# A change to a kernel

A Trainium2 kernel in raw Bass. Each change is traced through the code before it is run; then its result is given, and at the end why.

## The inputs

From the reference program:

~~~python
kernel_name = 'mk_sandwich_d1_jaxref_r4_b61a87'
_drawn_inputs = setup_inputs
def setup_inputs(seed: int=0):
    np.random.seed(seed)
    _w = jnp.asarray
    def _L0_attn_setup():
        import jax, jax.numpy as jnp
        import numpy as np
        N_IN = 256
        KSIZE = 31
        PAD_L = 30
        HEADS = 16
        key = jax.random.key(seed)
        k1, k2 = jax.random.split(key)
        B, T, C = (2, 512, N_IN)
        x = jax.random.normal(k1, (B, T, C), dtype=jnp.float32)
        w_lin = jax.random.normal(k2, (HEADS * KSIZE, C), dtype=jnp.float32) * (1.0 / np.sqrt(C))
        return {'x': x, 'w_lin': w_lin}
    _L0_attn_in = _L0_attn_setup()
    def _L0_ffn_setup():
        import jax, jax.numpy as jnp
        import numpy as np
        HIDDEN = 256
        MOE_FF = 128
        SHARED_FF = 704
        NUM_EXPERTS = 16
        TOP_K = 2
        NORM_TOPK = True
        key = jax.random.key(seed)
        ks = jax.random.split(key, 8)
        s = 0.02
        return {'layer_input': jax.random.normal(ks[0], (1, 512, HIDDEN), dtype=jnp.float32), 'gate_w': jax.random.normal(ks[1], (NUM_EXPERTS, HIDDEN), dtype=jnp.float32) * s, 'w_gate_up': jax.random.normal(ks[2], (NUM_EXPERTS, HIDDEN, 2 * MOE_FF), dtype=jnp.float32) * s, 'w_down': jax.random.normal(ks[3], (NUM_EXPERTS, MOE_FF, HIDDEN), dtype=jnp.float32) * s, 'shared_w_gate': jax.random.normal(ks[4], (SHARED_FF, HIDDEN), dtype=jnp.float32) * s, 'shared_w_up': jax.random.normal(ks[5], (SHARED_FF, HIDDEN), dtype=jnp.float32) * s, 'shared_w_down': jax.random.normal(ks[6], (HIDDEN, SHARED_FF), dtype=jnp.float32) * s, 'shared_gate_w': jax.random.normal(ks[7], (1, HIDDEN), dtype=jnp.float32) * s}
    _L0_ffn_in = _L0_ffn_setup()
    _d = {'L0_attn_x': _L0_attn_in['x'], 'L0_attn_w_lin': _L0_attn_in['w_lin'], 'L0_ffn_gate_w': _L0_ffn_in['gate_w'], 'L0_ffn_w_gate_up': _L0_ffn_in['w_gate_up'], 'L0_ffn_w_down': _L0_ffn_in['w_down'], 'L0_ffn_shared_w_gate': _L0_ffn_in['shared_w_gate'], 'L0_ffn_shared_w_up': _L0_ffn_in['shared_w_up'], 'L0_ffn_shared_w_down': _L0_ffn_in['shared_w_down'], 'L0_ffn_shared_gate_w': _L0_ffn_in['shared_gate_w']}
    _x0 = _d['L0_attn_x']
    _d['L0_attn_x'] = jax.random.normal(jax.random.fold_in(jax.random.key(seed), 1), (4, 2048, 256), dtype=_x0.dtype)
    del _x0
    return _d
def setup_inputs(seed=0):
    import zlib
    import numpy as np
    out = dict(_drawn_inputs(seed))
    spreads = {}
    factors = {}
    for name, (base, spread) in spreads.items():
        noise = np.random.default_rng([zlib.crc32(name.encode()), seed]).standard_normal(out[name].shape)
        drawn = base * np.exp(spread * noise) if base else spread * noise
        out[name] = jnp.asarray(drawn.astype(out[name].dtype))
    for name, factor in factors.items():
        out[name] = (out[name] * factor).astype(out[name].dtype)
    return out
~~~

## The kernel

This version passes the check below. Parts that the changes do not touch are left out, as marked.

~~~python
from contextlib import ExitStack
import concourse.bass as bass
from concourse import mybir
F32 = mybir.dt.float32
F32R = mybir.dt.float32r
BF16 = mybir.dt.bfloat16
U32 = mybir.dt.uint32
I32 = mybir.dt.int32
ALU = mybir.AluOpType
ACT = mybir.ActivationFunctionType
AX = mybir.AxisListType
P = 128
BATCH, SEQ, C = 4, 2048, 256
T = BATCH * SEQ
HEADS, KS, HC = 16, 31, 16
CC = C // P
J = 32
# ... lines 18 to 22 left out
MW = SLOT_C + HS
CB = 8
NCH = NB // CB
NT = T // P
FF, E, MF = 704, 16, 128
FT = 6
FL = FF - (FT - 1) * P
GW = 18
TOPK = 2
NBLK = T * TOPK // P + E - 1
SLOTS = (NBLK + 1) * P
NBK = NBLK + 1
EPS = 1e-5
def wait_apart(eng, passed, sem, value):
    eng.wait_ge(sem, value)
    eng.sem_inc(passed, 1)
def build_program(nc, x, xp, wd, gw, wsh, wdn, we, out):
    first_d = nc.dram_tensor("first_stores", [8, P, 4], F32).ap()
    xn_d = nc.dram_tensor("xn_scratch", [BATCH, NBB + 1, J, C], F32).ap()
    yn_d = nc.dram_tensor("yn_scratch", [NT, P, C], F32).ap()
    ynt_d = nc.dram_tensor("ynt_scratch", [NT, P, CC, P], F32).ap()
# ... lines 44 to 49 stand in the diff
        ident = sb("ident", [P, P])
        ones = sb("ones", [P, P])
        neg_half = sb("neg_half", [P, 4])
        eps = sb("eps", [P, 4])
        logits = sb("logits", [P, NT, GW])
        slots = sb("slots", [P, NT, TOPK], U32)
        share = sb("share", [P, NT, TOPK])
        shgate = sb("shgate", [P, NT])
        ids = sb("ids", [P, NBK], U32)
        block_expert = sb("block_expert", [1, NBK + 12], I32)
        banks = ctx.enter_context(nc.psum_tensor("bank", [P, 8, 512], F32))
        pb = [banks[:, i] for i in range(8)]
        top = TopTwo(nc, logits, sb, ctx.enter_context(nc.semaphore("top_step")))
        low = Area(ctx, nc, "low_parts", 4 * (CC * 2 * FF + FT * C))
        split = [sb("gh", [P, CC, 2 * FF], F32R), low.put("gl", [P, CC, 2 * FF], F32R, 0),
                 sb("dh", [P, FT, C], F32R), low.put("dl", [P, FT, C], F32R, 4 * CC * 2 * FF)]
        raw = low.put("graw", [P, CC, 2 * FF], F32, 0), low.put("draw", [P, FT, C], F32, 4 * CC * 2 * FF)
        sems = {n: ctx.enter_context(nc.semaphore("sh_" + n)) for n in Shared.SEMS}
        rows = Area(ctx, nc, "rows", 3 * 8192)
        turned = (rows.put("yt", [P, 2, 4, CC, P], F32, 0), rows.put("yh", [P, 2, CC, 512], F32R, 8192),
                  rows.put("yl", [P, 2, CC, 512], F32R, 16384))
        sh = Shared(nc, sems, split, turned, ynt_d, shgate, pb)
        attention(nc, x, xp, wd, gw, wsh, wdn, split, raw, rows, sems, turned, sh, xn_d, yn_d, ynt_d, x2_d, ident, ones, neg_half, eps, logits, top, banks, pb)
        work = Area(ctx, nc, "work", 3 * 8192)
        sh.work_in(work)
        yo = work.put("yo", [P, 8, C], F32, 16384)
        so = sb("so", [P, 4, C])
        s_kept = ctx.enter_context(nc.semaphore("kept"))
        x_full = ctx.enter_context(nc.semaphore("e_x_full"))
        yo_out = [ctx.enter_context(nc.semaphore(f"e_yo_out{k}")) for k in range(8)]
        xg_in = [ctx.enter_context(nc.semaphore(f"e_xg_in{k}")) for k in range(8)]
        with ExitStack() as inner:
            parts = Area(inner, nc, "expert_parts", 2 * E * 3 * C * 4)
            eh = parts.put("eh", [P, E, 3 * C], F32R, 0)
            el = parts.put("el", [P, E, 3 * C], F32R, E * 3 * C * 4)
# ... lines 85 to 91 stand in the diff
    def __init__(self, ctx, nc, name, size):
        self.nc, self.start = nc, -(-nc.sbuf_base // 32) * 32
        ctx.enter_context(nc.sbuf_tensor(name, [P, size // 4 + 8], F32))
    def put(self, name, shape, dt, at):
        return self.nc.alloc_sbuf_tensor_at(name, shape, dt, offset=self.start + at)
class TopTwo:
    EARLY = NT - 8
    def __init__(self, nc, logits, sb, s_step):
        self.nc, self.logits, self.s_step, self.steps = nc, logits, s_step, 0
        self.iota = sb("iota_i", [P, E], I32)
        self.rev = sb("rev", [P, E])
        self.best = sb("best", [P, TOPK, NT])
        self.which = sb("which", [P, TOPK, NT])
    def done(self, ve, ins):
        self.steps += 1
        ins.then_inc(self.s_step, 1)
        ve.wait_ge(self.s_step, self.steps)
# ... lines 109 to 111 left out
    def find(self, ve, lo, hi, pick, rest):
# ... lines 113 to 115 left out
        for k in range(TOPK):
# ... lines 117 to 119 left out
            self.done(ve, v.tensor_tensor(pick[:], src, self.over_experts(best, n), ALU.is_equal))
            self.done(ve, v.tensor_tensor(pick[:], pick[:], rv, ALU.mult))
            self.done(ve, v.tensor_reduce(which, pick[:], AX.X, ALU.max))
            if k == 0:
                self.done(ve, v.tensor_tensor(pick[:], rv, self.over_experts(which, n), ALU.is_equal))
                self.done(ve, v.scalar_tensor_tensor(rest[:], pick[:], -3e38, lg, ALU.mult, ALU.add))
# ... lines 126 to 140 left out
def attention(nc, x, xp, wd, gw, wsh, wdn, split, raw, rows, sems, turned, sh, xn_d, yn_d, ynt_d, x2_d, ident, ones, neg_half, eps, logits, top, banks, pb):
# ... lines 142 to 144 left out
    with ExitStack() as ctx:
        def sb(name, shape, dt=F32):
            return ctx.enter_context(nc.sbuf_tensor(name, shape, dt))
        def sem(name):
            return ctx.enter_context(nc.semaphore(name))
# ... lines 150 to 220 left out
        def _(sp):
            def load_x(n):
                sp.wait_ge(s["xn_ok"], n * 2 + 2)
                sp.dma_start(xt[:, n % 2], x_blk[n // NPR, :, bass.ds(n % NPR * 2, 2), :]).then_inc(s[f"x_in{n % 2}"], 16)
# ... lines 225 to 229 left out
            def load_xs(n):
                q = n % 2
                if n == 0:
                    wait_apart(sp, s["sp_passed"], s["padded"], 64)
                    wait_apart(sp, s["sp_passed"], s["places_ok"], PLACES)
# ... lines 235 to 243 left out
            def load_xr(n):
                sp.wait_ge(s["x2_ok"], n * 2 + 2)
                sp.dma_start(xr[:, n % 2], x_nat[bass.ds(n * 2, 2)].rearrange("t p c -> p t c")).then_inc(s[f"xr_in{n % 2}"], 16)
            def store_x2(n):
                sp.wait_ge(s["x2_ok"], n * 2 + 6)
                sp.dma_start(x2_d[bass.ds(n * 2, 2)].rearrange("t p c -> p t c"), x2[:, n % 2]).then_inc(s[f"x2_out{n % 2}"], 16)
            def store_yn(n):
                sp.wait_ge(s["yn_ok"], n * 2 + 6)
                sp.dma_start(yn_d[bass.ds(n * 2, 2)].rearrange("t p c -> p t c"), yn[:, n % 2]).then_inc(s[f"yn_out{n % 2}"], 16)
# ... lines 253 to 281 left out
        def _(po):
# ... lines 283 to 285 left out
            nc.gpsimd.memset(ident[:], 0.0).then_inc(s["consts"], 1)
            po.wait_ge(s["zeros"], 1)
            po.wait_ge(s["consts"], 3)
            nc.gpsimd.affine_select(out=ident[:], in_=ident[:], compare_op=ALU.not_equal, fill=1.0, base=0,
                                    pattern=[[-1, P]], channel_multiplier=1).then_inc(s["ident_ok"], 1)
            def places(i):
                if i == 0:
                    nc.gpsimd.memset(xbd[:, 0], 0.0).then_inc(s["places_ok"], 1)
                if i == 1:
                    nc.gpsimd.memset(xbd[:, 1], 0.0).then_inc(s["places_ok"], 1)
                if i == 2:
                    nc.gpsimd.memset(ones[:], 1.0).then_inc(s["consts"], 1)
                    nc.gpsimd.memset(mask[:], 1.0).then_inc(s["consts"], 1)
                    nc.gpsimd.iota(top.iota[:], pattern=[[-1, E]], base=E, channel_multiplier=0).then_inc(s["consts"], 1)
                    po.wait_ge(s["consts"], 6)
                    po.wait_ge(s["places_ok"], 2)
                if 3 <= i < 3 + HS:
                    k = i - 3
                    part = slice(32 * k, 32 * k + 32)
                    po.wait_ge(s["norm_ok"], i + 4)
                    nc.gpsimd.memset(xbd[part, :, :, SLOT_C + k:SLOT_C + k + 1, :], 1.0).then_inc(s["places_ok"], 1)
                    nc.gpsimd.affine_select(out=mask[part, 0], in_=mask[part, 0], compare_op=ALU.is_ge, fill=0.0, base=-2,
                                            pattern=[[-1, J]], channel_multiplier=1).then_inc(s["places_ok"], 1)
                    nc.gpsimd.affine_select(out=mask[part, 1], in_=mask[part, 1], compare_op=ALU.is_ge, fill=0.0, base=0,
                                            pattern=[[1, J]], channel_multiplier=-1).then_inc(s["places_ok"], 1)
                    po.wait_ge(s["places_ok"], 5 + 4 * k)
                    nc.gpsimd.affine_select(out=mask[part, 1], in_=mask[part, 1], compare_op=ALU.is_ge, fill=0.0, base=J - 2,
                                            pattern=[[-1, J]], channel_multiplier=1).then_inc(s["places_ok"], 1)
                    po.wait_ge(s["places_ok"], 6 + 4 * k)
            def scales(n, q, mv_, rstd_, shift_, k, lo, hi):
                w = hi - lo
                nc.gpsimd.tensor_tensor(rstd_[:, q, lo:hi], mv_[:, q, lo:hi, 1], eps[:, 0:w], ALU.add).then_inc(s[f"var{k}_ok"], 1)
                nc.gpsimd.tensor_tensor(shift_[:, q, lo:hi], zero[:, 0:w], mv_[:, q, lo:hi, 0], ALU.subtract).then_inc(s[f"var{k}_ok"], 1)
                po.wait_ge(s[f"var{k}_ok"], n * 2 + 2)
                nc.gpsimd.tensor_tensor(rstd_[:, q, lo:hi], rstd_[:, q, lo:hi], neg_half[:, 0:w], ALU.pow).then_inc(s[f"dev{k}_ok"], 1)
                po.wait_ge(s[f"dev{k}_ok"], n + 1)
                nc.gpsimd.tensor_tensor(shift_[:, q, lo:hi], shift_[:, q, lo:hi], rstd_[:, q, lo:hi], ALU.mult).then_inc(s[f"norm{k}_ok"], 1)
            def scales1(n):
                po.wait_ge(s["mv_ok"], n * 2 + 2)
                scales(n, n % 2, mv, rstd, shift, "", 0, 2)
            def scales23(h, i):
                if i < NCH:
                    po.wait_ge(s["mv2_ok"], (h * NCH + i) * 2 + 2)
                if i >= 2:
                    po.wait_ge(s["mv3_ok"], (h * NCH + i - 2) * 2 + 2)
                scales(h * (NCH + 2) + i, i % 2, mv2, rstd2, shift2, 2, 0 if i < NCH else 2, 4 if i >= 2 else 2)
            def residual(n):
                q = n % 2
                po.wait_ge(s[f"xr_in{q}"], n // 2 * 16 + 16)
                if n > 1:
                    po.wait_ge(s[f"x2_out{q}"], n // 2 * 16)
                    po.wait_ge(s["yn_ok"], n * 2 + 2)
                for t in range(2):
                    po.wait_ge(s["z_ok"], n * 2 + t + 1)
                    nc.gpsimd.tensor_tensor(x2[:, q, t], av[:, q, t], xr[:, q, t], ALU.add).then_inc(s["x2_ok"], 1)
            def taps_step(h, i):
# ... lines 342 to 344 left out
                if h == 0 and 9 <= i < 13:
                    part = slice((i - 9) % 2 * FF, (i - 9) % 2 * FF + FF)
                    po.wait_ge(s["g_hi"], i - 8)
                    nc.gpsimd.tensor_tensor(gl[:, (i - 9) // 2, part], graw[:, (i - 9) // 2, part],
                                            gh[:, (i - 9) // 2, part].bitcast(F32), ALU.subtract)
                if h == 0 and 13 <= i < 16:
                    po.wait_ge(s["g_hi"], i - 8)
# ... lines 352 to 357 left out
            po.sem_inc(s["x2_ok"], 4)
            flow(taps_step, product_step)
        @block.vector
        def _(ve):
# ... lines 362 to 388 left out
            def masked(n):
# ... lines 390 to 392 left out
                if n == 0:
                    wait_apart(ve, s["ve_passed"], s["places_ok"], PLACES)
                ve.wait_ge(s["pso_full"], n + 1)
                for g in range(NG):
                    nc.vector.tensor_tensor(
                        am[:, q, g],
                        probs[:, bass.ds(i * CB, CB), g, None, :].to_broadcast([P, CB, 2, J]),
                        mask[:, None].to_broadcast([P, CB, 2, J]), ALU.mult).then_inc(s["am_ok"], 1)
            def divided(n):
                q = n % 2
                for t in range(2):
# ... lines 404 to 409 left out
                    nc.vector.tensor_tensor(
# ... lines 411 to 413 left out
                        ALU.mult).then_inc(s["av_ok"], 1)
# ... lines 415 to 446 left out
            ve.wait_ge(s["lg_ok"], top.EARLY + 2)
# ... lines 448 to 539 left out
        def _(pe):
# ... lines 541 to 543 left out
            def turn_x(n):
                if n == NPR:
                    pe.wait_ge(s["av_ok"], (NCH - 1) * 2 + 4)
                for u in range(2):
# ... lines 548 to 550 left out
                    for c in range(CC):
                        ins = nc.tensor.transpose(psx[u][:, c * P:(c + 1) * P], xn[:, n % 2, u, c * P:(c + 1) * P], ident[:])
                    ins.then_inc(s["psx_full"], 1)
            def taps(n):
# ... lines 555 to 557 left out
                for u in range(2):
# ... lines 559 to 562 left out
                    for c in range(CC):
                        if n == 0:
                            pe.wait_ge(s["w_lo"], c + 1)
                        for a, w in ((xth, wh), (xth, wl), (xtl, wh)):
                            ins = nc.tensor.matmul(psl[q][u][:], a[:, q, u, c * P:(c + 1) * P],
# ... lines 568 to 570 left out
                    ins.then_inc(s["psl_full"], 1)
            def turn_e(n):
                for u in range(2):
                    pe.wait_ge(s["exp_ok"], n * 2 + u + 1)
                    for g in range(NG):
                        ins = nc.tensor.transpose(pse[u][:, g * P:(g + 1) * P],
                                                  ew[:, n % 2, u, g].rearrange("p k r -> p (k r)"), ident[:])
                    ins.then_inc(s["pse_full"], 1)
            def products(n, t):
# ... lines 580 to 582 left out
                for g in range(NG):
                    pe.wait_ge(s["am_ok"], n * NG + g + 1)
                    for side in range(2):
                        for b in range(CB // 2):
                            e = t * (CB // 2) + b
                            ins = nc.tensor.matmul(pso[q][t][J * b:J * b + J, g * MW:(g + 1) * MW],
                                                   am[:, q, g, e, side], xbd[:, q, e + side, :, g],
                                                   start=(g == 0 and side == 0), stop=(g == NG - 1 and side == 1),
                                                   skip_group_check=True)
                if t == 1:
                    ins.then_inc(s["pso_full"], 1)
            def turn_yn(n):
                for t in range(2):
# ... lines 596 to 598 left out
                    for c in range(CC):
                        ins = nc.tensor.transpose(psy[t][:, c * P:(c + 1) * P], yn[:, n % 2, t, c * P:(c + 1) * P], ident[:])
                    ins.then_inc(s["psy_full"], 1)
            def router(n):
# ... lines 603 to 605 left out
                for t in range(2):
                    for c in range(CC):
                        ins = nc.tensor.matmul(psy[t][:, 0:GW], ynt[:, n % 2, t, c], gws[:, c, :],
                                               start=(c == 0), stop=(c == CC - 1))
                    ins.then_inc(s["psg_full"], 1)
# ... lines 611 to 614 left out
            def product_step(h, i):
                at(h, i - 6, router)
                at(h, i, lambda n: products(n, 0))
                at(h, i - 5, turn_yn)
                at(h, i, lambda n: products(n, 1))
                if h == 1 and NCH + 2 <= i < NCH + 6:
                    part = i - NCH - 2
                    if part % 2 == 0:
                        pe.wait_ge(s["av_ok"], HALVES * NCH * 2 + part)
# ... lines 624 to 630 stand in the diff
    def __init__(self, nc, sems, split, turned, ynt_d, shgate, pb):
        self.nc, self.ynt_d, self.shgate, self.pb = nc, ynt_d, shgate, pb
        self.gh, self.gl, self.dh, self.dl = split
        self.yt, self.yh, self.yl = turned
        self.s = sems
    def work_in(self, area):
        self.sg = area.put("sg", [P, 2, 512], F32, 0)
        self.hf = area.put("hf", [P, 2, 512], F32, 4096)
        self.hh = area.put("hh", [P, 4, 512], F32R, 8192)
        self.hl = area.put("hl", [P, 4, 512], F32R, 16384)
    @staticmethod
    def size(m):
        return P if m < FT - 1 else FL
    @staticmethod
    def result(n, t):
        bank = 4 if n < FIRST else 4 + 2 * (n % 2)
# ... lines 647 to 649 left out
    def silu(self, act, n, m):
        f, k = self.size(m), m % 2
        act.wait_ge(self.s["gu_full"], n * FT + m + 1)
        self.nc.scalar.activation(self.sg[0:f, k], self.pb[2 * k][0:f, :], ACT.Silu).then_inc(self.s["sg_ok"], 1)
    def inner_high(self, act, n, m):
        f, k, g = self.size(m), m % 2, (m + FT * n) % 4
        act.wait_ge(self.s["hf_ok"], n * FT + m + 1)
        self.nc.scalar.activation(self.hh[0:f, g], self.hf[0:f, k], ACT.Copy).then_inc(self.s["hh_ok"], 1)
    def leave(self, act, n, to):
        act.wait_ge(self.s["dn_full"], n + 1)
        for t in range(4):
            o, done = to(t)
            bank, part = self.result(n, t)
            self.nc.scalar.activation(o, self.pb[bank][:, None, part], ACT.Copy,
# ... lines 664 to 666 left out
    def gated(self, ve, n, m):
        f, k = self.size(m), m % 2
        ve.wait_ge(self.s["sg_ok"], n * FT + m + 1)
        up = self.pb[2 * k + 1][:] if m < FT - 1 else self.pb[2 * k][FL:2 * FL, :]
        self.nc.vector.tensor_tensor(self.hf[0:f, k], self.sg[0:f, k], up, ALU.mult).then_inc(self.s["hf_ok"], 1)
    def inner_low(self, ve, n, m):
        f, k, g = self.size(m), m % 2, (m + FT * n) % 4
        ve.wait_ge(self.s["hh_ok"], n * FT + m + 1)
# ... lines 675 to 677 left out
    def gate_up(self, pe, n, m, halves=(0, 1)):
# ... lines 679 to 681 left out
        if n * FT + m > 1:
            pe.wait_ge(self.s["hf_ok"], n * FT + m - 1)
        for half in halves if m < FT - 1 else (0,):
            col = (2 * m + half) * P
            j = 0
            for c in range(CC):
                for w, y in ((self.gh, self.yh), (self.gh, self.yl), (self.gl, self.yh)):
                    ins = self.nc.tensor.matmul(self.pb[2 * k + half][:], w[:, c, col:col + P], y[:, n % 2, c, :],
                                                start=(j == 0), stop=(j == 5))
                    j += 1
        if 1 in halves:
            ins.then_inc(self.s["gu_full"], 1)
    def down(self, pe, n, m):
        g = (m + FT * n) % 4
        pe.wait_ge(self.s["hl_ok"], n * FT + m + 1)
        terms = ((self.hh, self.dh), (self.hh, self.dl), (self.hl, self.dh))
        if m == FT - 1:
            terms = terms[0:2]
        for t in range(4):
            bank, part = self.result(n, t)
            o = self.pb[bank][:, part]
            for j, (a, w) in enumerate(terms):
                ins = self.nc.tensor.matmul(o, a[:, g, t * P:(t + 1) * P], w[:, m, :],
                                            start=(m == 0 and t % 2 == 0 and j == 0), stop=(m == FT - 1 and j == 1),
                                            skip_group_check=True)
        if m == FT - 1:
            ins.then_inc(self.s["dn_full"], 1)
    def products(self, pe, lo, hi, between):
# ... lines 710 to 712 left out
        for n in range(lo, hi):
            for m in range(FT):
                if m + 2 < FT:
                    self.gate_up(pe, n, m + 2)
                elif n + 1 < hi:
                    self.gate_up(pe, n + 1, m + 2 - FT)
# ... lines 719 to 726 left out
                            yh[:, n % 2].bitcast(F32).rearrange("p c (t n) -> p t c n", t=4),
                            ALU.subtract).then_inc(sems["yl_ok"], 1)
def load_turned(eng, sems, yt, ynt_d, n):
    if n > 1:
        eng.wait_ge(sems["yl_ok"], n - 1)
    eng.dma_start(yt[:, n % 2], ynt_d[n * 4:n * 4 + 4].rearrange("t p c n -> p t c n")).then_inc(sems[f"yt_in{n % 2}"], 16)
# ... lines 733 to 747 stand in the diff
    with ExitStack() as ctx:
        def sb(name, shape, dt=F32):
            return ctx.enter_context(nc.sbuf_tensor(name, shape, dt))
# ... lines 751 to 761 stand in the diff
        edge = sb("edge", [P, E + 1])
        cnt = sb("cnt", [P, E])
        nblk = sb("nblk", [P, E])
        cblk = sb("cblk", [P, E])
        base = sb("base", [P, E])
        slot_f = sb("slot_f", [P, TOPK, NT])
        row_f = sb("row_f", [P, TOPK, NT])
        blk_f = sb("blk_f", [P, TOPK, NT])
# ... lines 770 to 772 left out
        def by_tile(name, at, dt=F32):
            return parts.put(name, [P, NT, E], dt, at)
        def by_expert(name, at):
            return parts.put(name, [P, E, NT], F32, at)
        hot = [by_tile(f"hot{k}", half_l + 4096 * k) for k in range(TOPK)]
        cs, ones_l, upto = by_expert("cs", half_l + 8192), by_expert("ones_l", half_l + 12288), by_expert("upto", half_l + 16384)
        pos = by_tile("pos", half_l + 20480)
        both = by_tile("both", half_h, F32R)
        at = by_tile("at", half_h + 4096)
        below = parts.put("below", [P, P], F32, half_h + 8192)
        below_r = parts.put("below_r", [P, P], F32R, half_h + 8704)
# ... lines 784 to 793 stand in the diff
            def load_expert(e):
                if e > 1:
                    sp.wait_ge(s["e_lo"], e - 1)
                sp.dma_start(eraw[:, e % 2:e % 2 + 1], we[e:e + 1].rearrange("e p w -> p e w")).then_inc(s[f"e_in{e % 2}"], 16)
            for n in range(FIRST):
                for m in range(FT):
                    k = n * FT + m
                    if m == 1:
                        load_turned(sp, sems, turned[0], ynt_d, n + 2)
                    if m == 3 and n > 0:
                        sp.wait_ge(s["so_ok"], n * 4)
                        sp.dma_start(sh_d[n * 4 - 4:n * 4].rearrange("t p c -> p t c"), so[:]).then_inc(s_kept, 16)
                    if k in LOAD_AT:
                        load_expert(LOAD_AT[k])
            sp.wait_ge(s["so_ok"], FIRST * 4)
            sp.dma_start(sh_d[FIRST * 4 - 4:FIRST * 4].rearrange("t p c -> p t c"), so[:]).then_inc(s_kept, 16)
        @block.gpsimd
        def _(po):
            nc.gpsimd.iota(blk_i[:], pattern=[[P, NBT]], base=0, channel_multiplier=1).then_inc(s["iota_ok"], 1)
            nc.gpsimd.memset(below[:], 1.0).then_inc(s["below_ok"], 1)
            nc.gpsimd.memset(ones_l[:], 1.0).then_inc(s["iota_ok"], 1)
# ... lines 815 to 832 stand in the diff
        def _(act):
            act.preload_act_table(ACT.Silu)
            nc.scalar.activation(ones_r[:], ones[:], ACT.Copy)
            act.wait_ge(s["below_ok"], 2)
            nc.scalar.activation(below_r[:], below[:], ACT.Copy).then_inc(s["below_ok"], 1)
            def exponents():
# ... lines 839 to 843 left out
            def leave(n):
                if n > 0:
                    act.wait_ge(s_kept, n * 16)
                sh.leave(act, n, lambda t: (so[:, t:t + 1], s["so_ok"]))
            for n in range(FIRST):
                for m in range(FT):
                    k = n * FT + m
# ... lines 851 to 858 left out
                    if k in COPY_AT:
                        e = COPY_AT[k]
                        act.wait_ge(s[f"e_in{e % 2}"], e // 2 * 16 + 16)
                        nc.scalar.activation(eh[:, e:e + 1], eraw[:, e % 2:e % 2 + 1], ACT.Copy).then_inc(s["e_hi"], 1)
        def leave_last(act):
            act.wait_ge(s_kept, (FIRST - 1) * 16)
            sh.leave(act, FIRST - 1, lambda t: (so[:, t:t + 1], s["so_ok"]))
        @block.vector
        def _(ve):
            v = nc.vector
            def done(ins):
                top.done(ve, ins)
# ... lines 871 to 873 left out
            def chosen():
# ... lines 875 to 877 left out
                v.tensor_tensor(both[:], hot[0][:], hot[1][:], ALU.add).then_inc(s["both_ok"], 1)
            def weights():
                ve.wait_ge(s["exp_ok"], 2)
                done(v.tensor_scalar(den[:], gap[:], -1.0, -1.0, ALU.mult, ALU.add))
                done(v.reciprocal(share[:, :, 0], den[:]))
                done(v.tensor_tensor(share[:, :, 1], gap[:], share[:, :, 0], ALU.mult))
                done(v.tensor_scalar(zs[:], zs[:], -1.0, -1.0, ALU.mult, ALU.add))
                done(v.reciprocal(shgate[:], zs[:]))
            def counts():
                half = NT // 2
                ve.wait_ge(s["sums_ok"], 2)
                ve.wait_ge(s["iota_ok"], 4)
                done(v.tensor_copy(cs[:, :, 0:half], pb[6][:].rearrange("p (t e) -> p e t", e=E)))
                v.tensor_copy(cs[:, :, half:NT], pb[7][:].rearrange("p (t e) -> p e t", e=E)).then_inc(s["cs_ok"], 1)
                ve.wait_ge(s["cs_ok"], 1)
                done(v.tensor_tensor_scan(upto[:].rearrange("p e t -> p (e t)"), ones_l[:].rearrange("p e t -> p (e t)"),
                                          cs[:].rearrange("p e t -> p (e t)"), 0.0, ALU.mult, ALU.add))
            def bases():
                done(v.memset(edge[:, 0:1], 0.0))
                done(v.tensor_copy(edge[:, 1:E + 1], upto[:, :, NT - 1]))
                done(v.tensor_tensor(cnt[:], edge[:, 1:E + 1], edge[:, 0:E], ALU.subtract))
                done(v.tensor_scalar(nblk[:], cnt[:], 1.0 / P, (P - 1.0) / (2 * P), ALU.mult, ALU.add))
                done(v.tensor_scalar(nblk[:], nblk[:], 8388608.0, 8388608.0, ALU.add, ALU.subtract))
                done(v.tensor_tensor_scan(cblk[:], ones_l[:, 0, 0:E], nblk[:], 0.0, ALU.mult, ALU.add))
                done(v.tensor_tensor(base[:], cblk[:], nblk[:], ALU.subtract))
                done(v.scalar_tensor_tensor(base[:], base[:], float(P), edge[:, 0:E], ALU.mult, ALU.subtract))
            def before():
                done(v.tensor_tensor(upto[:], upto[:], cs[:], ALU.subtract))
                done(v.tensor_tensor(upto[:], upto[:], base[:, :, None].to_broadcast([P, E, NT]), ALU.add))
            def places():
                half = NT // 2
                ve.wait_ge(s["sums_ok"], 4)
                for k in range(2):
                    done(v.tensor_tensor(pos[:, half * k:half * k + half], pb[6 + k][:].rearrange("p (t e) -> p t e", e=E),
                                         upto[:, :, half * k:half * k + half].rearrange("p e t -> p t e"), ALU.add))
            def slots_of(k):
                done(v.tensor_tensor(at[:], hot[k][:], pos[:], ALU.mult))
                done(v.tensor_reduce(slot_f[:, k], at[:], AX.X, ALU.add))
                done(v.tensor_copy(slots[:, :, k], slot_f[:, k]))
# ... lines 917 to 925 stand in the diff
                done(v.tensor_tensor(passed[:], cblk[:, None, :].to_broadcast([P, NBT, E]),
# ... lines 927 to 944 stand in the diff
                for m in range(FT):
                    k = n * FT + m
# ... lines 947 to 959 stand in the diff
                    if k == 1:
                        chosen()
                    if k == 3:
                        counts()
                    if k == 4:
                        bases()
# ... lines 966 to 971 left out
                        slots_of(0)
                    if k == 8:
                        slots_of(1)
                    if k == 9:
                        rows_and_blocks()
                        block_columns()
# ... lines 978 to 1001 stand in the diff
                    pe.wait_ge(s["below_ok"], 3)
                    pe.wait_ge(s["both_ok"], 1)
                    sums(ones_r)
                if k == 4:
                    pe.wait_ge(s["cs_ok"], 1)
                    sums(below_r)
                if k == 11:
                    pe.wait_ge(s["bcol_ok"], 1)
# ... lines 1010 to 1017 stand in the diff
                    pe.sem_inc(x_full, 8)
                    pe.wait_ge(sems["hf_ok"], FIRST * FT - 1)
                    for b in range(2):
                        pe.wait_ge(xg_in[b], 16)
                        for c in range(CC):
                            ins = nc.tensor.transpose(pb[b][:, c * P:(c + 1) * P], xg[:, b, c * P:(c + 1) * P], ident[:])
                        ins.then_inc(x_full, 1)
            sh.products(pe, 0, FIRST, between)
        return leave_last
def experts(nc, block, sh, leave_last, sems, eh, el, xg, xg_in, x_full, yo, yo_out, s_kept, ids, first_d, yn_d, yg_d, ident, ones, block_expert, pb):
    with ExitStack() as ctx:
        def sb(name, shape, dt=F32):
            return ctx.enter_context(nc.sbuf_tensor(name, shape, dt))
        def sem(name):
            return ctx.enter_context(nc.semaphore(name))
# ... lines 1033 to 1040 left out
        names = "xh_ok xl_ok gu_full sg_ok hm_ok ht_full hh_ok hl_ok y_full yo_ok".split()
        s = {n: sem("e_" + n) for n in names}
        s["x_full"] = x_full
        px, pg, ph, py = pb[0:2], pb[2:4], pb[4:6], pb[6:8]
        AHEAD = R - 2
        FROM = 2
        TO = FROM + (NBK - AHEAD - FROM) // R * R
        def steps(eng, step, first=0):
# ... lines 1049 to 1053 left out
            for n in range(TO, NBK + 2):
# ... lines 1055 to 1057 left out
        def parts(n, r, *work):
# ... lines 1059 to 1062 left out
        def _(sp):
# ... lines 1064 to 1067 left out
            for k in range(R):
                sp.dma_start(first_d[k], ones[:, 0:4]).then_inc(yo_out[k], 16)
            steps(sp, lambda n, r: parts(n, r, (-2, store)))
            for k in range(R):
                sp.wait_ge(yo_out[k], 16 + NBK // R * 16)
        @block.gpsimd
        def _(po):
            po.wait_ge(sems["e_lo"], E)
            for b in range(R // 2, NBK):
                if b >= R:
                    po.wait_ge(s["x_full"], b + 1)
                gather_rows(nc, rows(b % R), yn_d, ids, b).then_inc(xg_in[b % R], 16)
        @block.tensor
        def _(pe):
            def turn_x(b, r):
                pe.wait_ge(xg_in[r], (b - r) * (16 // R) + 16)
                for c in range(CC):
                    ins = nc.tensor.transpose(px[r % 2][:, c * P:(c + 1) * P], rows(r)[:, c * P:(c + 1) * P], ident[:])
                ins.then_inc(s["x_full"], 1)
# ... lines 1087 to 1091 left out
            def gate_up(b, r):
# ... lines 1093 to 1095 left out
                for c in range(CC):
                    for a, w in ((xh, eh), (xh, el), (xl, eh)):
                        ins = nc.tensor.matmul(pg[r % 2][:, 0:2 * MF], a[:, r % 2, c * P:(c + 1) * P],
# ... lines 1099 to 1102 left out
                ins.then_inc(s["gu_full"], 1)
            def turn_h(b, r):
                pe.wait_ge(s["hm_ok"], b + 3)
                nc.tensor.transpose(ph[r % 2][:, 0:P], hm[:, r % 2], ident[:]).then_inc(s["ht_full"], 1)
            def down(b, r):
# ... lines 1108 to 1110 left out
                for j, (a, w) in enumerate(((hh, eh), (hh, el), (hl, eh))):
                    ins = nc.tensor.matmul(py[r % 2][:, 0:C], a[:, r % 2], w[:, bass.ds(e, 1), 2 * C:3 * C],
                                           start=(j == 0), stop=(j == 2))
                ins.then_inc(s["y_full"], 1)
            find(0)
            gate_up(0, 0)
            pe.wait_ge(sems["so_ok"], FIRST * 4)
            for n in range(NBK + 2):
                parts(n, n % R, (2, turn_x), (-1, turn_h), (1, gate_up), (-2, down))
        @block.scalar
        def _(act):
            def x_high(b, r):
                act.wait_ge(s["x_full"], b + 1 + R)
# ... lines 1124 to 1135 left out
            steps(act, lambda n, r: parts(n, r, (2, x_high), (-1, h_high), (1, silu)))
        @block.vector
        def _(ve):
# ... lines 1139 to 1143 left out
            def gated(b, r):
                ve.wait_ge(s["sg_ok"], b + 1)
                nc.vector.tensor_tensor(hm[:, r % 2], sg[:, r % 2], pg[r % 2][:, MF:2 * MF], ALU.mult).then_inc(s["hm_ok"], 1)
# ... lines 1147 to 1150 left out
                ve.wait_ge(s["y_full"], b + 1)
                ve.wait_ge(yo_out[r], (b - r) * (16 // R) + 16)
                nc.vector.tensor_copy(yo[:, r], py[r % 2][:, 0:C]).then_inc(s["yo_ok"], 1)
            steps(ve, lambda n, r: parts(n, r, (2, x_low), (-1, h_low), (1, gated), (-2, leave)), -2)
def shared_and_combine(nc, block, sh, yo_out, sems, split, turned, ynt_d, x2_d, yg_d, s_kept, sh_d, neg_half, eps, slots, share, shgate, out, pb):
    out_t = out.rearrange("a (n p) c -> (a n) p c", p=P)
# ... lines 1157 to 1166 stand in the diff
            kept += not own
    order += [(CHUNKS - 1) * 2, (CHUNKS - 1) * 2 + 1]
    UNITS = len(order)
    place = {unit: i for i, unit in enumerate(order)}
    steps = [(n, m) for n in range(FIRST, CHUNKS) for m in range(FT)]
    behind = {at: k + (6 if sums_at[at] % 2 == 0 else 5) for k, at in enumerate(steps) if at in sums_at}
# ... lines 1173 to 1175 left out
    with ExitStack() as ctx:
        def sb(name, shape, dt=F32):
            return ctx.enter_context(nc.sbuf_tensor(name, shape, dt))
        y = sb("cy", [P, R, 2, TOPK, C])
# ... lines 1180 to 1184 left out
        names = "so_ok s1_ok s2_ok s3_ok st_ok mv_ok var_ok dev_ok z_ok o_ok".split()
# ... lines 1186 to 1190 left out
        def _(sp):
            for i in range(UNITS + 4):
                if i < UNITS:
# ... lines 1194 to 1196 left out
                    if unit < EARLY:
                        if i == 0:
                            sp.wait_ge(s_kept, FIRST * 16)
                        sp.dma_start(ff[:, r], sh_d[2 * unit:2 * unit + 2].rearrange("t p c -> p t c")).then_inc(s[f"in{r}"], 16)
# ... lines 1201 to 1209 left out
        def _(po):
            for k in range(8):
                po.wait_ge(yo_out[k], 16 + NBK // 8 * 16)
            def gather(i):
                r, unit = i % R, order[i]
                if i >= R:
                    po.wait_ge(s["s2_ok"], (i - R) * 2 + 2)
                for t in range(2):
                    for j in range(TOPK):
                        nc.gpsimd.indirect_dma_start(out=y[:, r, t, j], out_offset=None, in_=yg_d,
                                                     in_offset=bass.IndirectOffsetOnAxis(ap=slots[:, 2 * unit + t, j:j + 1], axis=0)
                                                     ).then_inc(s[f"y_in{r}"], 16)
            def scales(i):
                r = i % R
                po.wait_ge(s["mv_ok"], i * 2 + 4)
                nc.gpsimd.tensor_tensor(rstd[:, r:r + 2], mv[:, r:r + 2, :, 1], eps[:].rearrange("p (a b) -> p a b", a=2), ALU.add
                                        ).then_inc(s["var_ok"], 1)
                po.wait_ge(s["var_ok"], i // 2 + 1)
# ... lines 1228 to 1264 left out
        def _(ve):
            def sums(i):
# ... lines 1267 to 1270 left out
                for t in range(2):
# ... lines 1272 to 1274 left out
                    nc.vector.scalar_tensor_tensor(ff[:, r, t], y[:, r, t, 0], share[:, k:k + 1, 0], ff[:, r, t],
                                                   ALU.mult, ALU.add).then_inc(s["s1_ok"], 1)
                for t in range(2):
                    k = 2 * unit + t
                    ve.wait_ge(s["s1_ok"], i * 2 + t + 1)
                    nc.vector.scalar_tensor_tensor(ff[:, r, t], y[:, r, t, 1], share[:, k:k + 1, 1], ff[:, r, t],
                                                   ALU.mult, ALU.add).then_inc(s["s2_ok"], 1)
# ... lines 1282 to 1287 left out
            def routed_sums(i):
                r = i % R
                ve.wait_ge(s[f"y_in{r}"], (i // R + 1) * 64)
                for t in range(2):
                    k = 2 * order[i] + t
                    nc.vector.tensor_scalar(ff[:, r, t], y[:, r, t, 0], share[:, k, 0:1], None, ALU.mult).then_inc(s["s1_ok"], 1)
                for t in range(2):
                    k = 2 * order[i] + t
                    ve.wait_ge(s["s1_ok"], i * 2 + t + 1)
                    nc.vector.scalar_tensor_tensor(ff[:, r, t], y[:, r, t, 1], share[:, k:k + 1, 1], ff[:, r, t],
                                                   ALU.mult, ALU.add).then_inc(s["s2_ok"], 1)
            def last_sums(i):
                r, first = i % R, i * 2 - UNITS * 2 + 4
                ve.wait_ge(sems["dn_full"], CHUNKS)
                for t in range(2):
# ... lines 1303 to 1305 left out
                    nc.vector.scalar_tensor_tensor(ff[:, r, t], pb[bank][:, part], shgate[:, k:k + 1], ff[:, r, t],
                                                   ALU.mult, ALU.add).then_inc(s["s3_ok"], 1)
# ... lines 1308 to 1313 left out
            def finish(i):
# ... lines 1315 to 1317 left out
                for t in range(2):
                    ve.wait_ge(s["z_ok"], i * 2 + t + 1)
                    nc.vector.scalar_tensor_tensor(x2[:, r, t], ff[:, r, t], rstd[:, r, t:t + 1], x2[:, r, t],
                                                   ALU.mult, ALU.add).then_inc(s["o_ok"], 1)
            for n in range(FIRST, CHUNKS):
                for m in range(FT):
# ... lines 1324 to 1330 left out
                    if (n, m) == (FIRST, 0):
                        for k in range(8):
                            ve.wait_ge(yo_out[k], 16 + NBK // 8 * 16)
# ... lines 1334 to 1376 left out
~~~

## The check

Each version is built for the chip and then run in the instruction-level simulator with its race detector on. The run must end, and the outputs must be finite and agree with the reference within bounds. A version can fail by a data race, a semaphore race, a deadlock, NaN or inf, wrong values, a read of memory that it has not written, or a refusal by the build. The simulator fills memory that was never written with NaN and refuses most reads of bytes that still belong to an earlier tile.

## Change 1, to the kernel above

~~~diff
--- before.py
+++ after.py
@@ -44,6 +44,7 @@
     x2_d = nc.dram_tensor("x2_scratch", [NT, P, C], F32).ap()
     sh_d = nc.dram_tensor("shared_scratch", [4 * FIRST, P, C], F32).ap()
     yg_d = nc.dram_tensor("expert_rows", [SLOTS, C], F32).ap()
+    list_d = nc.dram_tensor("token_list", [P, NBK], U32).ap()
     with ExitStack() as ctx:
         def sb(name, shape, dt=F32):
             return ctx.enter_context(nc.sbuf_tensor(name, shape, dt))
@@ -85,7 +86,7 @@
             xg = inner.enter_context(nc.sbuf_tensor("xg", [P, 4, C], F32))
             block = ctx.enter_context(nc.Block())
             leave_last = route_and_share(nc, block, sh, sems, we, split, parts, eh, el, xg, xg_in, turned, ynt_d, yn_d, logits, slots, share, shgate, ids,
-                            block_expert, ident, ones, top, so, s_kept, sh_d, x_full, pb)
+                            block_expert, ident, ones, top, so, s_kept, sh_d, list_d, x_full, pb)
             experts(nc, block, sh, leave_last, sems, eh, el, xg, xg_in, x_full, yo, yo_out, s_kept, ids, first_d, yn_d, yg_d, ident, ones, block_expert, pb)
         shared_and_combine(nc, block, sh, yo_out, sems, split, turned, ynt_d, x2_d, yg_d, s_kept, sh_d, neg_half, eps, slots, share, shgate, out, pb)
 class Area:
@@ -624,7 +625,7 @@
                     sh.gate_up(pe, 0, part // 2, (part % 2,))
             flow(taps_step, product_step)
 CHUNKS = T // 512
-FIRST = 7
+FIRST = 8
 LATER = CHUNKS - FIRST
 class Shared:
     SEMS = "yt_in0 yt_in1 yh_ok yl_ok gu_full sg_ok hf_ok hh_ok hl_ok dn_full so_ok e_lo".split()
@@ -733,15 +734,12 @@
 def gather_rows(nc, to, yn_d, ids, b):
     return nc.gpsimd.indirect_dma_start(out=to, out_offset=None, in_=yn_d.rearrange("n p c -> (n p) c"),
                                         in_offset=bass.IndirectOffsetOnAxis(ap=ids[:, b:b + 1], axis=0))
-GROUP = 5
 LISTS = NT * TOPK
-GROUPS = -(-LISTS // GROUP)
-LIST_FROM = 10
-COPY_AT = {4 + 2 * e: e for e in range(13)} | {36: 13, 38: 14, 40: 15}
-LOW_AT = {5 + 2 * e: e for e in range(13)} | {37: 13, 39: 14, 41: 15}
-LOAD_AT = {2 * e: e for e in range(15)} | {38: 15}
+COPY_AT = {4 + 2 * e: e for e in range(E)}
+LOW_AT = {5 + 2 * e: e for e in range(E)}
+LOAD_AT = {2 * e: e for e in range(E)}
 def route_and_share(nc, block, sh, sems, we, split, parts, eh, el, xg, xg_in, turned, ynt_d, yn_d, logits, slots, share, shgate, ids,
-                    block_expert, ident, ones, top, so, s_kept, sh_d, x_full, pb):
+                    block_expert, ident, ones, top, so, s_kept, sh_d, list_d, x_full, pb):
     NBT = -(-NBK // P)
     LATE = NT - top.EARLY
     rev, best = top.rev, top.best
@@ -751,11 +749,8 @@
         eraw = sb("eraw", [P, 2, 3 * C])
         blk_i = sb("blk_i", [P, NBT], I32)
         blk = sb("blk", [P, NBT])
-        col_i = sb("col_i", [P, NBK], I32)
-        col = sb("col", [P, NBK], BF16)
-        ids_f = sb("ids_f", [P, NBK])
-        own_i = sb("own_i", [P, 2], I32)
-        own = sb("own", [P, 2])
+        token = sb("token", [P, NT], I32)
+        place = sb("place", [P, TOPK, NT], U32)
         gap = sb("gap", [P, NT])
         den = sb("den", [P, NT])
         zs = sb("zs", [P, NT])
@@ -784,10 +779,8 @@
         ones_r = parts.put("ones_r", [P, P], F32R, half_h + 9216)
         pick = parts.put("pick", [P, LATE, E], F32, half_h + 9728)
         rest = parts.put("rest", [P, LATE, E], F32, half_h + 10240)
-        in_row = parts.put("in_row", [P, 2 * GROUP, P], BF16, 15 * 3 * C * 4)
-        in_blk = parts.put("in_blk", [P, 2 * GROUP, 2, NBK], BF16, (E + 13) * 3 * C * 4)
         names = """e_in0 e_in1 e_hi iota_ok below_ok gap_ok exp_ok both_ok sums_ok cs_ok bcol_ok turn_ok
-            rows_ok listed_ok rowed_ok taken_ok ids_ok""".split()
+            places_ok listed cleared ids_in""".split()
         s = {n: ctx.enter_context(nc.semaphore("r_" + n)) for n in names} | {n: sems[n] for n in ("so_ok", "e_lo")}
         @block.sync
         def _(sp):
@@ -815,18 +808,22 @@
             po.wait_ge(s["below_ok"], 1)
             nc.gpsimd.affine_select(out=below[:], in_=below[:], compare_op=ALU.is_gt, fill=0.0, base=0,
                                     pattern=[[1, P]], channel_multiplier=-1).then_inc(s["below_ok"], 1)
-            nc.gpsimd.iota(col_i[:], pattern=[[1, NBK]], base=0, channel_multiplier=0).then_inc(s["iota_ok"], 1)
-            nc.gpsimd.iota(own_i[:], pattern=[[0, 2]], base=0, channel_multiplier=1).then_inc(s["iota_ok"], 1)
-            for g in range(GROUPS):
-                if g == 0:
-                    po.wait_ge(s["rows_ok"], 1)
-                if g > 1:
-                    po.wait_ge(s["taken_ok"], g - 1)
-                for j in range(g * GROUP, min(g * GROUP + GROUP, LISTS)):
-                    t, k, w = j // TOPK, j % TOPK, j % (2 * GROUP)
-                    ins = nc.gpsimd.tensor_scalar(in_row[:, w], col[:, 0:P], row_f[:, k, t:t + 1], None, ALU.is_equal)
-                ins.then_inc(s["rowed_ok"], 1)
-            po.wait_ge(s["ids_ok"], 1)
+            nc.gpsimd.iota(token[:], pattern=[[P, NT]], base=0, channel_multiplier=1).then_inc(s["iota_ok"], 1)
+            nc.gpsimd.memset(ids[:], 0).then_inc(s["iota_ok"], 1)
+            po.wait_ge(s["iota_ok"], 4)
+            nc.gpsimd.dma_start(list_d, ids[:]).then_inc(s["cleared"], 16)
+            po.wait_ge(s["cleared"], 16)
+            po.wait_ge(s["places_ok"], 1)
+            for j in range(LISTS):
+                t, k = j // TOPK, j % TOPK
+                if j >= 16:
+                    po.wait_ge(s["listed"], (j - 15) * 16)
+                nc.gpsimd.indirect_dma_start(out=list_d.rearrange("p (b o) -> (p b) o", o=1),
+                                             out_offset=bass.IndirectOffsetOnAxis(ap=place[:, k, t:t + 1], axis=0),
+                                             in_=token[:, t:t + 1], in_offset=None).then_inc(s["listed"], 16)
+            po.wait_ge(s["listed"], LISTS * 16)
+            nc.gpsimd.dma_start(ids[:], list_d).then_inc(s["ids_in"], 16)
+            po.wait_ge(s["ids_in"], 16)
             for b in range(4):
                 gather_rows(nc, xg[:, b], yn_d, ids, b).then_inc(xg_in[b], 16)
         @block.scalar
@@ -917,9 +914,8 @@
             def rows_and_blocks():
                 done(v.tensor_scalar(blk_f[:], slot_f[:], 1.0 / P, -(P - 1.0) / (2 * P), ALU.mult, ALU.add))
                 done(v.tensor_scalar(blk_f[:], blk_f[:], 12582912.0, 12582912.0, ALU.add, ALU.subtract))
-                done(v.tensor_copy(own[:], own_i[:]))
-                done(v.tensor_copy(col[:], col_i[:]))
-                v.scalar_tensor_tensor(row_f[:], blk_f[:], -float(P), slot_f[:], ALU.mult, ALU.add).then_inc(s["rows_ok"], 1)
+                done(v.scalar_tensor_tensor(row_f[:], blk_f[:], -float(P), slot_f[:], ALU.mult, ALU.add))
+                v.scalar_tensor_tensor(place[:], row_f[:], float(NBK), blk_f[:], ALU.mult, ALU.add).then_inc(s["places_ok"], 1)
             def block_columns():
                 done(v.tensor_copy(blk[:], blk_i[:]))
                 done(v.memset(block_expert[:, NBK:], 0))
@@ -927,18 +923,8 @@
                                      blk[:, :, None].to_broadcast([P, NBT, E]), ALU.is_le))
                 done(v.tensor_reduce(bcol[:], passed[:], AX.X, ALU.add))
                 v.tensor_scalar(bcol[:], bcol[:], float(E - 1), None, ALU.min).then_inc(s["bcol_ok"], 1)
-            def listed(g):
-                if g > 1:
-                    ve.wait_ge(s["taken_ok"], g - 1)
-                for j in range(g * GROUP, min(g * GROUP + GROUP, LISTS)):
-                    t, k, w = j // TOPK, j % TOPK, j % (2 * GROUP)
-                    v.tensor_scalar(in_blk[:, w, 0], col[:], blk_f[:, k, t:t + 1], float(t), ALU.is_equal, ALU.mult)
-                    ins = v.tensor_scalar(in_blk[:, w, 1], col[:], blk_f[:, k, t:t + 1], own[:, 0:1], ALU.is_equal, ALU.mult)
-                ins.then_inc(s["listed_ok"], 1)
             def expert_low(e):
                 ve.wait_ge(s["e_hi"], e + 1)
-                if e == 13:
-                    ve.wait_ge(s["taken_ok"], GROUPS)
                 v.tensor_tensor(el[:, e:e + 1], eraw[:, e % 2:e % 2 + 1], eh[:, e:e + 1].bitcast(F32),
                                 ALU.subtract).then_inc(s["e_lo"], 1)
             for n in range(FIRST):
@@ -947,13 +933,6 @@
                     sh.gated(ve, n, m)
                     if m == 3:
                         sh.split_low(ve, n + 1)
-                    if k in LOW_AT and k > 34:
-                        expert_low(LOW_AT[k])
-                    if k == LIST_FROM + GROUPS + 1:
-                        ve.wait_ge(s["taken_ok"], GROUPS)
-                        done(v.tensor_copy(ids_f[:], pb[6][:, NBK:2 * NBK]))
-                        v.scalar_tensor_tensor(ids[:], pb[6][:, 0:NBK], float(P), ids_f[:], ALU.mult, ALU.add
-                                               ).then_inc(s["ids_ok"], 1)
                     sh.inner_low(ve, n, m)
                     if k == 0:
                         choose()
@@ -978,24 +957,14 @@
                     if k == 13:
                         ve.wait_ge(s["turn_ok"], 1)
                         done(v.tensor_copy(block_expert[:, 0:NBK], pb[7][0:1, 0:NBK]))
-                    if k in LOW_AT and k < 34:
+                    if k in LOW_AT:
                         expert_low(LOW_AT[k])
-                    if 0 <= k - LIST_FROM < GROUPS:
-                        listed(k - LIST_FROM)
         @block.tensor
         def _(pe):
             hb = both[:].rearrange("p t e -> p (t e)")
             def sums(of):
                 for k in range(2):
                     nc.tensor.matmul(pb[6 + k][:], of[:], hb[:, 512 * k:512 * k + 512], start=True, stop=True).then_inc(s["sums_ok"], 1)
-            def take(g):
-                pe.wait_ge(s["listed_ok"], g + 1)
-                pe.wait_ge(s["rowed_ok"], g + 1)
-                for j in range(g * GROUP, min(g * GROUP + GROUP, LISTS)):
-                    w = j % (2 * GROUP)
-                    ins = nc.tensor.matmul(pb[6][:, 0:2 * NBK], in_row[:, w], in_blk[:, w].rearrange("p v w -> p (v w)"),
-                                           start=(j == 0), stop=(j == LISTS - 1), skip_group_check=True)
-                ins.then_inc(s["taken_ok"], 1)
             def between(n, m):
                 k = n * FT + m
                 if k == 2:
@@ -1010,8 +979,6 @@
                     for c in range(NBT):
                         ins = nc.tensor.matmul(pb[7][0:1, c * P:(c + 1) * P], bcol[:, c:c + 1], ident[:], start=True, stop=True)
                     ins.then_inc(s["turn_ok"], 1)
-                if 0 <= k - LIST_FROM - 1 < GROUPS:
-                    take(k - LIST_FROM - 1)
                 if m == 0 and n > 0:
                     pe.wait_ge(s["so_ok"], n * 4)
                 if k == FIRST * FT - 1:
@@ -1157,10 +1124,9 @@
     R, AHEAD = 8, 4
     EARLY = FIRST * 2
     OPEN = 3
-    MORE = (FIRST + 2, FIRST + 4, FIRST + 6)
     order, sums_at, kept = [], {}, 0
     for n in range(FIRST, CHUNKS):
-        for m in range(FT - OPEN, FT) if n == FIRST else (0, 2, 3, 5) if n in MORE else (0, 2, 3) if n == CHUNKS - 1 else (2, 3, 5):
+        for m in range(FT - OPEN, FT) if n == FIRST else (0, 2, 3) if n == CHUNKS - 1 else (0, 2, 3, 5):
             own = n > FIRST and m in (2, 3)
             sums_at[n, m] = len(order)
             order.append((n - 1) * 2 + m - 2 if own else kept)
~~~

### Trace

1. The diff, in order.
- `list_d`, DRAM [P, NBK] U32, is added and passed on.
- `FIRST` goes 7 -> 8, which touches chunk banks, `sh_d`, `s_kept` and `so_ok` counts.
- `GROUP`, `GROUPS` and `LIST_FROM` go. The expert tables become e -> 4+2e, 5+2e and 2e.
- Tiles `col_i`, `col`, `ids_f`, `own_i`, `own`, `in_row` and `in_blk` go. `token` I32 and `place` U32 come in.
- Semaphores `rows_ok listed_ok rowed_ok taken_ok ids_ok` become `places_ok listed cleared ids_in`.
- Pool clears the list, scatters 128 times and reads the list back, in place of building `in_row`.
- Vector writes `place`. `listed(g)` and the `ids` evacuation go, and PE's `take` goes.
- `MORE` goes. Middle chunks all use (0, 2, 3, 5).

2. Sizes. NT = 64, NBLK = 128 + 15 = 143, NBK = 144, LISTS = 128. Per partition the removed tiles hold 576 + 288 + 576 + 8 + 8 = 1456 bytes. The added ones hold 256 + 512 = 768. Space shrinks, and four semaphores replace five.

3. Is the index right? `place = row_f * NBK + blk_f`, and the view `"p (b o) -> (p b) o"` puts (row, block) at row*144 + block. The maximum is 127*144 + 143 = 18431, inside 18432 and exact in fp32. Vector writes the U32 output from fp32 arithmetic, as the old `ids` write did. `row_f` is closed by `done` before `place` reads it.

4. Are the values right? `pattern=[[P, NT]]` with `channel_multiplier=1` gives token[p, t] = 128t + p. `gather_rows` indexes `"n p c -> (n p) c"`, the same number. Slots with no token keep 0 from the memset and fetch row 0, a written row. `token` is I32 and `list_d` is U32. The Trainium skill, "DMA: Bandwidth & Descriptors", allows a DMA that casts only from GpSimd, and this one is issued there.

5. First trips on Pool. `iota_ok` is raised by blk_i, ones_l, token and ids, which makes 4. That satisfies both Pool's wait and `counts`'s `ve.wait_ge(s["iota_ok"], 4)`. The clear reads `ids` after that wait, and `po.wait_ge(s["cleared"], 16)` orders it before every scatter. `places_ok` comes from the final write of `rows_and_blocks` at k = 9, which depends on nothing of Pool's later work, so no cycle forms.

6. The end of the list. `po.wait_ge(s["listed"], LISTS * 16)` needs 2048, the sum of all 128 increments, so every scatter has landed. The read into `ids` follows, and `ids_in` = 16 precedes the four gathers. The later gathers in `experts` are on the same queue after that wait. Final data is ordered.

7. Do two scatters touch the same bytes? Each (token, choice) pair has its own slot, hence its own `place`, within a DMA and across DMAs. The actual elements are disjoint. A checker that takes the indirect destination as all of `list_d` would see unordered writes from j = 0 and j = 1. The printed lines do not tell which it does, so this stays possible only. Transfers below 512 B also do read-modify-write on the chip, a further risk for neighbouring 4-byte entries.

8. The throttle inside the loop. `if j >= 16: po.wait_ge(s["listed"], (j - 15) * 16)`. Trips 0 to 15 issue sixteen DMAs without a wait, all with `.then_inc(s["listed"], 16)`. At j = 16 the wait is for 16, while increments worth 256 are pending. Any one of sixteen DMAs, or pieces of several, can meet it. At j = 64 the wait is for 784 with 1024 issued. At j = 127 it is for 1792 with 2032 issued.

9. Does the queue give an order that makes this unique? The same DMA page says that DMAs run on up to 16 engines which finish independently. It warns that two DMAs in flight on one semaphore let an intermediate count pass before the earlier one has landed, and asks for one semaphore per in-flight slot. Nothing in the loop orders scatter 1's increment after scatter 0's. The neighbours differ: `xg_in[b % R]`, `yo_out[k]`, `y_in{r}` and `e_in{e % 2}` have one semaphore per slot, and the totals (64 per `y_in` use) cover every pending increment. The wait at j = 16 can be met by different increments. No data depends on it, but the definition of a semaphore race is met.

10. Expert tables. `LOAD_AT` ends at k = 30, `COPY_AT` at 34 and `LOW_AT` at 35, below 48. Load e waits `e_lo` >= e-1, raised by low e-2 at k = 2e+1, and copy e comes at k = 2e+4. The removed `taken_ok` wait at e == 13 guarded `in_blk`, which is gone. The definitions of `half_h` and `half_l` are left out. Experts below 13 keep their old times.

11. Removed bank 6 accesses leave only the `sums` results, read at k = 3 and after `sums_ok` 4, and `pb[7]` at k = 13. Expert use of `py` comes after that on PE and Vector.

12. FIRST = 8. Stores to `sh_d` are seven in the loop and one after, which makes `s_kept` 128 = FIRST*16. Chunk 8's result takes bank 4, used by experts as `ph`. PE's `down` waits on `hl_ok`, raised by Vector after its earlier reads and behind ACT's `hh_ok`. ScalarE and VectorE are strict FIFO, so those reads are over.

13. Unit order. Kept units: 3 at n = 8, 2 each for n = 9..14, 1 at n = 15, so 16 = EARLY. Own units: 14. With the last two the total is 32 = NT/2. `behind` pairs (2,3) at 11 and (4,5) at 14, then (6,7) at 17 and (26,27) at 47, the last step. Rows are reused about 12 steps later, after `finish`. This closes.

14. Forecast. Values, counts and banks hold up. The fault present on every schedule is the throttle on `listed` from j = 16, with sixteen indistinguishable increments pending. A data race over a whole-tensor footprint of `list_d` is the rival, and it depends on how the checker treats indirect writes. A semaphore race is expected.

Verdict before the run: it fails with a semaphore race (chance of passing: 23 in 100).

### Result

The version failed with a semaphore race.

~~~text
SemaphoreRace: Pool (I-8117) waits for semaphore $207 r_listed >= 16, which can be met by Pool (I-8069) (incremented it to 16) and also by Pool (I-8114) (incremented it to 256): on hardware the wait may pass after either.
~~~

## Trying a fix

Steps 8 and 9 found it. In the message Pool waits at j = 16 for r_listed >= 16; I-8069, which raised it to 16, and I-8114, which raised it to 256, both belong to the sixteen pending scatters. A repair must make each wait cover every increment issued.

~~~diff
--- before.py
+++ after.py
@@ -817,6 +817,6 @@
             for j in range(LISTS):
                 t, k = j // TOPK, j % TOPK
-                if j >= 16:
-                    po.wait_ge(s["listed"], (j - 15) * 16)
+                if j > 0 and j % 16 == 0:
+                    po.wait_ge(s["listed"], j * 16)
                 nc.gpsimd.indirect_dma_start(out=list_d.rearrange("p (b o) -> (p b) o", o=1),
                                              out_offset=bass.IndirectOffsetOnAxis(ap=place[:, k, t:t + 1], axis=0),
~~~

At j = 16, 32, up to 112, the wait now asks for j * 16, exactly what scatters 0 to j - 1 add, and later increments are issued after it. The final 2048 is unchanged, at most sixteen scatters stay in flight, and no semaphore or memory is added. The remaining risk is a data race between scatters of one batch, should their footprint count as all of list_d; a second risk lies in left-out lines that FIRST = 8 touches. Chance of passing: 64 in 100.

The patched version passed the check.

The pass confirms that no wait on `listed` is ambiguous now; the patched version was not run on a chip. The patch cures the fault but drains each batch of sixteen before the next, giving up the overlap between batches. The cause's "must make each wait cover every increment issued" is too strict: only increments on the semaphore waited for matter, and one that the wait does not count is safe when it is ordered after the wait or after the increments that the wait counted. Nothing gives the scatters of one batch such an order, so here the full count is what makes the wait unambiguous.

## Why change 1 failed

A wait for a count of DMA increments races when an increment that it does not count is ordered neither after the wait nor after the increments that it counts. The Trainium skill's page "DMA: Bandwidth & Descriptors" gives the ground: a DMA's increments come from up to 16 engines that finish independently, so those of two pending scatters have no order. Before the change, the list was paced by `taken_ok`, which only PE raised, one group after another in its program order.

On a chip (not run), the ambiguous wait was only a throttle: scatters hit distinct `place` values, and the read-back into `ids` followed the full 2048.

The trace in hindsight. The forecast was right. Steps 8 and 9 decided it, and their counts at j = 16, 64 and 127 recount correctly; step 9's "No data depends on it" holds. The patched version still leaves up to 16 scatters of a batch unordered, so step 7's doubt about a whole-tensor footprint of `list_d` is settled for the simulator. Step 7's read-modify-write risk for 4-byte entries remains in the patched version and is not run on a chip. Step 10's `half_h` and `half_l`, and step 13's row reuse after `finish`, rested on left-out lines, and the pass supports them for the simulator only.

To carry over. When a change throttles a stream of DMAs on one semaphore, compare each wait value with the sum of all increments issued by then. If it is smaller, ask whether every increment left out is ordered after the ones counted. If it is not, the wait names no particular DMA. Batches with full-count waits remove that, on one semaphore or on alternating ones.
